# A change to a kernel

A Trainium2 kernel in raw Bass. Each change is traced through the code before it is run; then its result is given, and at the end why.

## The inputs

From the reference program:

~~~python
kernel_name = 'mk_adaln_d1_jaxref_r4_bd0e4c'
~~~

The reference program's inputs, by name, type and shape:

~~~text
L0_attn_hidden_states: float32 [4, 1024, 256]
L0_attn_Wq: float32 [256, 256]
L0_attn_Wk: float32 [256, 256]
L0_attn_Wv: float32 [256, 256]
L0_attn_Wg: float32 [256, 256]
L0_attn_Wo: float32 [256, 256]
L0_attn_lepe_w: float32 [256, 1, 5]
L0_attn_lepe_b: float32 [256]
L0_ffn_router_weight: float32 [32, 256]
L0_ffn_e_score_bias: float32 [32]
L0_ffn_gate_up_proj: float32 [32, 256, 256]
L0_ffn_down_proj: float32 [32, 256, 128]
L0_ffn_shared_gate_w: float32 [256, 256]
L0_ffn_shared_up_w: float32 [256, 256]
L0_ffn_shared_down_w: float32 [256, 256]
L0_c: float32 [4, 256]
L0_wmod: float32 [256, 1536]
~~~

## The kernel

This version passes the check below. Parts that the changes do not touch are left out, as marked.

~~~python
from contextlib import ExitStack
import numpy as np
import concourse.bass as bass
from concourse import mybir
F32 = mybir.dt.float32
I32 = mybir.dt.int32
U32 = mybir.dt.uint32
ALU = mybir.AluOpType
ACT = mybir.ActivationFunctionType
AX_X = mybir.AxisListType.X
PE, DVE, ACTE, SP = mybir.EngineType.PE, mybir.EngineType.DVE, mybir.EngineType.Activation, mybir.EngineType.SP
P = 128
B, S, D = 4, 1024, 256
H, DK = 8, 32
HW = DK // 2
C = D // P
HC = H // C
TILES = S // P
HALF = 512
HALVES = S // HALF
TPH = HALF // P
KW = P + HC
VW = KW
WIDE = TPH - 1
PAIRS = TILES // 2
T = B * S
NT = T // P
TAPS = 5
PAD = TAPS // 2
E, I, TOPK = 32, 128, 6
WCOLS = C * 2 * I + D
DOWN = C * 2 * I
MOD = 6 * D
EPS = 1e-5
GATE_MIN = 0.25
NORM_MIN = 1e-12
SENTINEL, MARK = -3e38, -2e38
RSQRT_SEED = float(0x5F3759DF)
ROW = D + 2 * E
REGION = T + P
BLOCKS = T * TOPK // P + E
OUT_ROWS = TOPK * T
BUF = 8
ROUNDS = BLOCKS // BUF
FIN = 4
AHEAD = 16
BY_PE = [[4, 5] if n in (0, 4) else [3, 4, 5] for n in range(8)]
BY_DVE = [[k for k in range(TOPK) if k not in by_pe] for by_pe in BY_PE]
EVERY = 3
LAPS = 2
UNROLL = LAPS * BUF
DUO = 2
DUOS = BLOCKS // DUO
DUOS_OF = UNROLL // DUO
AT_ONCE = 8
OUTS = UNROLL - 2
METAS = UNROLL + BUF
PART = TPH
PARTS = NT // PART
ORDER = [0, 1, PARTS - 2, PARTS - 1] + list(range(2, PARTS - 2))
BEFORE = 6
LAST, AMONG = [BEFORE], [BEFORE + 1]
TAIL = [0, 1, 2, 3, LAST[0], 4, 5] + AMONG
UNIT = PART // 2
UNITS = [(i, n) for i in AMONG for n in range(PART // UNIT)]
assert sorted(TAIL) == list(range(PARTS))
CLEAR = FIN - 1
UNDER = (E - 1) * WCOLS // (PART * D) - CLEAR * TOPK
LATEST = 2
MIDDLE = 3
FULL = (T - S) * TOPK // P - E
assert FULL == BLOCKS // 2 and FULL % UNROLL == 0
FIRST_UNIT = FULL // UNROLL - len(UNITS)
UNIT_LOADS = FIRST_UNIT * LAPS
def adaln_block_kernel(nc, x, w_q, w_k, w_v, w_g, w_o, lepe_w, lepe_b, w_router, e_bias, w_experts,
                       w_sg, w_su, w_sd, c_t, w_mod, rope_dim, consts, rank_consts, out):
    ctx = ExitStack()
    with ctx:
        def sb(name, shape, dt=F32):
            return ctx.enter_context(nc.sbuf_tensor(name, shape, dt))
        def psum(name, shape):
            return ctx.enter_context(nc.psum_tensor(name, shape, F32))
        def sem(name):
            return ctx.enter_context(nc.semaphore(name))
        rows = nc.dram_tensor("expert_rows", ((E + 1) * REGION, ROW), F32, kind="Internal").ap()
        h2_cols = nc.dram_tensor("h2_cols", (PARTS - 2, P, C, HALF), F32, kind="Internal").ap()
        outs = nc.dram_tensor("expert_outs", (OUT_ROWS, D), F32, kind="Internal").ap()
        gate_rows = nc.dram_tensor("gate_rows", (1, B, 2, D), F32, kind="Internal").ap()
        ps_narrow = psum("ps_narrow", [P, 2, 512])
        ps_wide = psum("ps_wide", [P, 2, 2, 512])
        ps_kv = psum("ps_kv", [P, C, 512])
        x2 = sb("x2", [P, NT, D])
        mod_row = sb("mod_row", [P, B, 2, D])
        cst = sb("cst", [P, 2 * P + HC])
        ident = cst[:, 0:P]
        kv_mask = cst[:, P:2 * P + HC]
        rcst = sb("rcst", [P, 2 * P + E + TILES + BLOCKS + 1])
        before = rcst[:, 0:P]
# ... lines 99 to 114 left out
        ARENA = 40544
# ... lines 116 to 131 left out
        at[0] = 0
        fin = [[take(PART, D) for _ in range(TOPK)] for _ in range(FIN)]
        assert at[0] <= wall_end and 0 < UNDER < TOPK
        at[0] = 0
        wq = take(C, D)
# ... lines 137 to 143 left out
        EARLY = at[0] // WCOLS
# ... lines 145 to 188 left out
        FIRST_AT, SECOND_AT = [0, 0, 1, 3], 2
# ... lines 190 to 203 left out
        tab_of = [take(3, FULL, overlay=left_at, rows_=1), take(3, FULL, overlay=counted_at, rows_=1)]
        started = take(FULL, overlay=counted_at + 3 * FULL, rows_=E)
        assert left_at + 3 * FULL <= left_at + TILES * (E + 2) + TILES * 8
        routing_end, at[0] = at[0], routing_at
        xbt = take(2, DUO * C * P)
        hid = take(2, DUO * P)
        blocks_end = at[0]
        at[0] = max(at[0], routing_end, blocks_end + C * HALF)
        wsg = take(C, D)
        wsu = take(C, D)
        wsd = take(C, D)
        ring_at = at[0]
        xb = take(BUF, ROW)
        hrow_even = take(TILES, ROW, overlay=ring_at)
        assert BUF == TILES
        at[0] = max(at[0], ring_at + 2 * C * HALF)
        hrows = [hrow_even, hrow_odd]
        LATE_AT = h1_at - C * HALF
        LATE = E - LATE_AT // WCOLS
        late = [take(C, HALF, overlay=LATE_AT + i * C * HALF) for i in range(3)]
        xb_end = take(BUF, ROW, overlay=hrow_at)
        in_ranks = take(C, HALF, overlay=blocks_end)
        tail_at = at[0]
        tail_in = [take(C, HALF) for _ in range(2)]
        yb_second = take(OUTS - BUF, D, overlay=tail_at)
        yb = [(yb_second if u // BUF else yb_first)[:, u % BUF, :] for u in range(OUTS)]
        rope_at = at[0]
        in_rope = take(HALF)
        unit_mid = take(C, UNIT * P, overlay=tail_at + (OUTS - BUF) * D)
        in_two = [rcst[:, 0:HALF], in_rope]
        shared_in = ([late[2], late[1]] + [h2t[:, :, hf * HALF:(hf + 1) * HALF] for hf in range(HALVES)]
                     + [tail_in[0], h2t[:, :, 0:HALF], in_ranks, None])
        shared_cols = [[i[:, c, :] for c in range(C)] if i is not None else in_two for i in shared_in]
        mid = ([late[0], late[2]] + [take(C, HALF, overlay=h2_at + i * C * HALF) for i in range(2)]
               + [tail_in[1], tail_in[0], take(C, HALF, overlay=h2_at)])
        rope_rows = take(2, TILES, HW, overlay=rope_at)
        moments = take(TPH, 6, overlay=rope_at + 2 * TILES * HW)
        mean_var = take(TPH, 2, overlay=rope_at + 2 * TILES * HW + TPH * 6)
        slots_i = [sb(f"slot_i{n}", [P, TILES, TOPK], U32) for n in range(2)]
        spare_v, spare_a = sb("spare_v", [P, 1]), sb("spare_a", [P, 4])
        meta = sb("meta", [P, METAS, 2])
        meta_i = meta[:].bitcast(U32)
        s_w_mod, s_w_proj, s_w = sem("s_modulation_in"), sem("s_projections_in"), sem("s_weights_in")
        s_x_first, s_x_rest = [sem(f"s_x_first_in{hf}") for hf in range(HALVES)], sem("s_x_rest_in")
        s_w_gates, s_xhat_v = sem("s_gates_in"), sem("s_xhat_by_vector")
        s_stored = sem("s_padding_block_and_h2_stored")
        s_scat = [sem(f"s_rows_scattered{b}") for b in range(B)]
        s_pad = sem("s_padding_written")
        s_wall = sem("s_experts_in")
        s_shared_in = sem("s_shared_weights_in")
        s_h2p = {i: sem(f"s_h2_part_in{i}") for i in range(PARTS) if i not in (2, 3)}
        s_out = sem("s_out_written")
        s_cond, s_mod_sums = sem("s_condition_silu"), sem("s_modulation_summed")
        s_gates, s_gates_out = sem("s_gates_bounded"), sem("s_gates_stored")
        s_mod_row, s_bcol = sem("s_mod_rows"), sem("s_mod_columns")
        s_rs = sem("s_inverse_roots")
        s_pad_row = sem("s_pad_row")
        s_link = sem("s_dve_link")
        s_means = [sem("s_means1"), sem("s_means2")]
        s_squares = [sem("s_squares1"), sem("s_squares2")]
        s_xhat = sem("s_xhat")
        s_tr = sem("s_transposed")
        s_h1 = sem("s_h1_copied")
        s_kvt, s_kvc = sem("s_v_turned"), sem("s_v_copied")
        s_ropet, s_rope = sem("s_rope_turned"), sem("s_rope_copied")
        s_qkp, s_vp, s_gp = sem("s_qk_projected"), sem("s_vt_projected"), sem("s_g_projected")
        s_qk, s_qkread, s_vt, s_g = sem("s_qk_rotated"), sem("s_qk_read"), sem("s_vt_copied"), sem("s_g_copied")
        s_vsum = sem("s_v_summed")
        s_kv = sem("s_kv_summed")
        s_kvm = sem("s_kv_masked")
        s_num, s_att = sem("s_num_and_den_summed"), sem("s_attended_rows")
        s_attt, s_vrow, s_vrowc = sem("s_attended_turned"), sem("s_mean_v_in_rows"), sem("s_mean_v_copied")
        s_o = sem("s_o_gated")
        s_wo = sem("s_o_projected")
        s_wg = sem("s_wo_gated")
        s_x2 = sem("s_x2_added")
        s_xhat2 = sem("s_xhat2")
        s_tr2, s_h2t = sem("s_h2_transposed"), sem("s_h2t_copied")
        s_lg, s_lgm, s_exp = sem("s_logits"), sem("s_logits_shifted"), sem("s_exp")
        s_conv = sem("s_convolved")
        s_tap, s_hrow = sem("s_first_tap"), sem("s_rows_copied")
        s_rowt = sem("s_rows_turned")
        s_mask, s_rank, s_taken, s_slot = sem("s_chosen"), sem("s_ranked"), sem("s_ranks_taken"), sem("s_slots")
        s_sg, s_sgs = sem("s_shared_gate"), sem("s_shared_silu")
        s_su, s_sm = sem("s_shared_up"), sem("s_shared_mid")
        s_sd, s_sx = sem("s_shared_down"), sem("s_shared_added")
        s_ug, s_us, s_uu = sem("s_unit_gate"), sem("s_unit_silu"), sem("s_unit_up")
        s_um, s_ud, s_ux = sem("s_unit_mid"), sem("s_unit_down"), sem("s_unit_added")
        s_cnt, s_nb, s_end, s_cmp, s_find = (sem("s_counted"), sem("s_blocks_of"), sem("s_ends"), sem("s_compared"),
                                             sem("s_found"))
        s_table = sem("s_table")
        s_xb = [sem(f"s_block_in{i}") for i in range(BUF)]
        s_xb_end = [sem(f"s_last_block_in{i}") for i in range(BUF)]
        s_xbt, s_xbc = sem("s_block_transposed"), sem("s_block_copied")
        s_gu, s_hs, s_hm = sem("s_gate_up"), sem("s_silu"), sem("s_mid")
        s_meta = sem("s_weights_and_rows_kept")
        s_wgu = sem("s_block_weights_copied")
        s_y, s_yc = sem("s_down"), sem("s_down_weighted")
        s_put = [sem(f"s_outputs_put{i}") for i in range(UNROLL)]
        s_fin = [sem(f"s_outputs_in{i}") for i in range(PARTS)]
        s_fin_end = sem("s_latest_outputs_in")
        s_fin_pe = [sem(f"s_outputs_in_for_tensor{i}") for i in range(PARTS)]
        s_acc, s_read, s_res = sem("s_planes_summed"), sem("s_planes_read"), sem("s_result")
        summed = [ps_narrow, ps_kv]
        block = ctx.enter_context(nc.Block())
        x_v = x.rearrange("b (t p) d -> b p t d", p=P)
        out_v = out.rearrange("b (t p) d -> p (b t) d", p=P)
        GATES = 2 * D
        MOD_LOADS = [(ct, c_t), (wmod[:, :, 0:GATES], w_mod[:, :, 0:GATES])]
        PROJ_LOADS = [(cst[:], consts[:, 0:2 * P + HC]), (wq, w_q), (wk, w_k)]
        GATE_LOADS = [(rdim, rope_dim), (wv, w_v), (wg, w_g), (wmod[:, :, GATES:], w_mod[:, :, GATES:])]
        LOADS = [(rcst[:], rank_consts), (wo, w_o), (lw, lepe_w), (lb, lepe_b), (wr, w_router), (ebias, e_bias)]
        SHARED_LOADS = [(wsg, w_sg), (wsu, w_su), (wsd, w_sd)]
        WAIT_MOD, WAIT_PROJ, WAIT_W = 16 * len(MOD_LOADS), 16 * len(PROJ_LOADS), 16 * len(LOADS)
        WAIT_GATES = 16 * len(GATE_LOADS)
        def rounds(engine, body):
            body(0, True, False, True)
            for b in range(1, B - 1):
                body(b, True, True, True)
            body(B - 1, True, True, False)
            body(B, False, True, False)
        def out_banks(hf):
            return ps_kv[:] if hf else ps_wide[:, 0]
        def row_bank(p):
            return ps_narrow[:, 1 if p in (0, 3) else 0]
        def experts_from(engine, j):
            return nc.values_load_multi_w_load_instructions(
                table[0:1, 0, j:j + AT_ONCE], engines=(engine,), min_val=0, max_val=E - 1,
                skip_runtime_bounds_check_because="the table's experts are kept under E when it is made")[1]
        def unit_at(p):
            n = p // DUOS_OF - FIRST_UNIT
            return n if 0 <= n < len(UNITS) else None
        def gate_up_bank(p):
            return ps_kv[:, 1] if p % 3 == 2 else ps_wide[:, 0, p % 3]
        @block.sync
        def _(sp):
            for hf in range(HALVES):
                sp.dma_start(x2[:, hf * TPH:(hf + 1) * TPH, :], x_v[0][:, hf * TPH:(hf + 1) * TPH, :]).then_inc(s_x_first[hf], 16)
            for dst, src in MOD_LOADS:
                sp.dma_start(dst, src).then_inc(s_w_mod, 16)
            for dst, src in PROJ_LOADS:
                sp.dma_start(dst, src).then_inc(s_w_proj, 16)
            for dst, src in GATE_LOADS:
                sp.dma_start(dst, src).then_inc(s_w_gates, 16)
            for dst, src in LOADS:
                sp.dma_start(dst, src).then_inc(s_w, 16)
            for b in range(1, B):
                sp.dma_start(x2[:, b * TILES:(b + 1) * TILES, :], x_v[b]).then_inc(s_x_rest, 16)
            sp.wait_ge(s_gates, 1)
            sp.dma_start(gate_rows[0], gates4).then_inc(s_gates_out, 16)
            sp.wait_ge(s_gates_out, 16)
            sp.dma_start(mod_row[:], gate_rows.to_broadcast([P, B, 2, D])).then_inc(s_mod_row, 16)
            sp.wait_ge(s_pad_row, 1)
            sp.dma_start(rows[E * REGION:E * REGION + P, :], pad_row[:]).then_inc(s_stored, 16)
            def keep_h2(b):
                sp.wait_ge(s_h2t, (b + 1) * PAIRS)
                for hf in range(HALVES):
                    sp.dma_start(h2_cols[b * HALVES + hf], h2t[:, :, hf * HALF:(hf + 1) * HALF]).then_inc(s_stored, 16)
            for dst, src in SHARED_LOADS:
                sp.dma_start(dst, src).then_inc(s_shared_in, 16)
            def load_h2(i):
                if shared_in[i] is not None:
                    sp.dma_start(shared_in[i], h2_cols[ORDER[i]]).then_inc(s_h2p[i], 16)
                else:
                    for c in range(C):
                        sp.dma_start(shared_cols[i][c], h2_cols[ORDER[i]][:, c, :]).then_inc(s_h2p[i], 16)
            for b in range(B - 1):
                keep_h2(b)
            sp.wait_ge(s_stored, 16 + 16 * (B - 1) * HALVES)
            sp.wait_ge(s_gp, B * HALVES)
            load_h2(0)
            load_h2(1)
            load_h2(4)
            sp.wait_ge(s_kv, B)
            sp.wait_ge(s_conv, B)
            for e in range(EARLY):
                sp.dma_start(wall[:, e], w_experts[:, e]).then_inc(s_wall, 16)
            sp.wait_ge(s_x2, B * HALVES)
            for e in range(EARLY, E - LATE):
                sp.dma_start(wall[:, e], w_experts[:, e]).then_inc(s_wall, 16)
            sp.wait_ge(s_sd, 2)
            for e in range(E - LATE, E):
                sp.dma_start(wall[:, e], w_experts[:, e]).then_inc(s_wall, 16)
            sp.wait_ge(s_su, 3)
            load_h2(5)
            def write_padding(e):
                first = nc.values_load(pad_at[0:1, e:e + 1], engines=(SP,), min_val=0, max_val=E * REGION - P,
                                       skip_runtime_bounds_check_because="an expert has no more rows than there are tokens")
                sp.dma_start(rows[bass.ds(first, P), :], pad_row[:]).then_inc(s_pad, 16)
            def first_row_of(j):
                return nc.values_load(table[0:1, 1, bass.ds(j, 1)], engines=(SP,), min_val=0, max_val=E * REGION,
                                      skip_runtime_bounds_check_because="rows are kept within the padding block when the table is made")
            def load_blocks(g, first_round):
                at_rows = nc.values_load_multi_w_load_instructions(
                    table[0:1, 1, g * BUF:(g + 1) * BUF], engines=(SP,), min_val=0, max_val=E * REGION,
                    skip_runtime_bounds_check_because="rows are kept within the padding block when the table is made")[1]
                for u in range(BUF):
                    j = g * BUF + u
                    at_row = at_rows[u]
                    if not first_round and u % DUO == 0:
                        sp.wait_ge(s_meta, (j - BUF) // DUO + 1)
                    sp.dma_start(xb[:, u, :], rows[bass.ds(at_row, P), :]).then_inc(s_xb[u], 16)
            HALFWAY = FULL // BUF
            PADS = 3
            first_padded = HALFWAY - -(-E // PADS)
            sp.wait_ge(s_table, 1)
            for b in range(B - 1):
                sp.wait_ge(s_scat[b], 16 * TILES * TOPK)
            load_blocks(0, True)
            for g in range(1, HALFWAY):
                load_blocks(g, False)
                if g == UNIT_LOADS:
                    sp.wait_ge(s_table, 3)
                    for i in AMONG:
                        load_h2(i)
                at_expert = (g - first_padded) * PADS
                if 0 <= at_expert < E:
                    if at_expert == 0:
                        sp.wait_ge(s_table, 2)
                    for e in range(at_expert, min(at_expert + PADS, E)):
                        write_padding(e)
            sp.wait_ge(s_table, 3)
            sp.wait_ge(s_pad, 16 * E)
            sp.wait_ge(s_scat[B - 1], 16 * TILES * TOPK)
            load_blocks(HALFWAY, False)
            written = []
            def load_ahead(u):
                sp.dma_start(xb_end[:, u, :], rows[bass.ds(first_row_of(BLOCKS - BUF + u), P), :]).then_inc(s_xb_end[u], 16)
                for n in range(2 * u, 2 * u + 2):
                    written.append(sp.value_load(put_at[0:1, 1, n:n + 1], min_val=16 * HALFWAY // LAPS, max_val=16 * ROUNDS // LAPS))
            EARLY_IN = len(LAST)
            for g in range(HALFWAY + 1, HALFWAY + 1 + BUF):
                load_blocks(g, False)
                load_ahead(g - HALFWAY - 1)
                if g == HALFWAY + 1:
                    sp.wait_ge(s_ud, len(UNITS))
                if g - HALFWAY - 1 < EARLY_IN:
                    load_h2(LAST[g - HALFWAY - 1])
            for g in range(HALFWAY + 1 + BUF, ROUNDS - 1):
                load_blocks(g, False)
            def load_plane(n, k):
                first = ORDER[TAIL[n]] * PART * P
                landed = s_fin_pe[n] if k in BY_PE[n] else s_fin_end if (n, k) == (PARTS - 1, LATEST) else s_fin[n]
                sp.dma_start(fin[n % FIN][k], outs[k * T + first:k * T + first + PART * P, :].rearrange(
                    "(p t) d -> p t d", p=P)).then_inc(landed, 16)
            def wait_read(n, k):
                if k in BY_PE[n]:
                    sp.wait_ge(s_acc, n + 1)
                elif k:
                    sp.wait_ge(s_read, n + 1)
                else:
                    sp.wait_ge(s_res, n + 1)
            for u in range(UNROLL):
                sp.wait_ge(s_put[u], written[u])
            for n in range(CLEAR):
                for k in BY_PE[n] + BY_DVE[n]:
                    load_plane(n, k)
            for k in range(UNDER):
                load_plane(CLEAR, k)
            sp.wait_ge(s_y, DUOS)
            for k in range(UNDER, TOPK):
                load_plane(CLEAR, k)
            for n in range(FIN, PARTS):
                for k in BY_PE[n] + [k for k in (3, 1, 0, LATEST) if k not in BY_PE[n]]:
                    wait_read(n - FIN, k)
                    load_plane(n, k)
            for u in range(UNROLL):
                sp.wait_ge(s_put[u], 16 * ROUNDS // LAPS)
        @block.gpsimd
        def _(pool):
            last_row = nc.gpsimd.to_reg(E * REGION - 1)
            last_out = nc.gpsimd.to_reg(OUT_ROWS - 1)
            def scatter_row(b, n):
                t, k = n // TOPK, n % TOPK
                nc.gpsimd.indirect_dma_start(rows, bass.IndirectOffsetOnAxis(ap=slots_i[b % 2][:, t, k:k + 1], axis=0),
                                             hrows[b % 2][:, t, :], None, bounds_check=last_row,
                                             oob_is_err=True).then_inc(s_scat[b], 16)
            def scatter_rows(b, first, end):
                for n in range(first, end):
                    scatter_row(b, n)
            def wait_rows(b):
                pool.wait_ge(s_slot, b + 2)
                pool.wait_ge(s_hrow, 1 + (b + 1) * PAIRS)
            for b in range(B - 1):
                wait_rows(b)
                scatter_rows(b, 0, TILES * TOPK)
            wait_rows(B - 1)
            scatter_rows(B - 1, 0, 3)
            pool.wait_ge(s_sd, BEFORE - 1)
            scatter_rows(B - 1, 3, 6)
            pool.wait_ge(s_su, BEFORE)
            scatter_rows(B - 1, 6, 9)
            pool.wait_ge(s_sd, BEFORE)
            scatter_rows(B - 1, 9, 11)
            pool.wait_ge(s_gu, 1)
            scatter_rows(B - 1, 11, 14)
            pool.wait_ge(s_gu, 2)
            scatter_rows(B - 1, 14, AHEAD)
            for j in range(BLOCKS):
                u = j % UNROLL
                pool.wait_ge(s_yc, j + 1)
                nc.gpsimd.indirect_dma_start(outs, bass.IndirectOffsetOnAxis(ap=meta_i[:, j % METAS, 1:2], axis=0),
                                             yb[j % OUTS], None, bounds_check=last_out,
                                             oob_is_err=False).then_inc(s_put[u], 16)
                n = AHEAD + j // EVERY
                if j % EVERY == EVERY - 1 and n < TILES * TOPK:
                    scatter_row(B - 1, n)
        @block.scalar
        def _(act):
            act.wait_ge(s_slot, 1)
            nc.scalar.activation(spare_a[:, 1:2], spare_a[:, 3:4], ACT.Silu)
            def alone(n):
                nc.scalar.copy(spare_a[:, n:n + 1], spare_a[:, 3:4])
            def shared_silu(i):
                act.wait_ge(s_sg, i + 1)
                nc.scalar.activation(mid[i], ps_wide[:, 0], ACT.Silu).then_inc(s_sgs, 1)
            def norm_sums(norm, b, dump):
                at_norm = slice(SECOND_AT * TILES, (SECOND_AT + 1) * TILES) if norm else slice(
                    FIRST_AT[b] * TILES, (FIRST_AT[b] + 1) * TILES)
                neg_mean, squares = neg_means[:, at_norm], sq[:, at_norm]
                for t in range(TILES):
                    if norm == 1 and t % TPH == 0:
                        act.wait_ge(s_x2, b * HALVES + t // TPH + 1)
                        alone(t // TPH)
                    elif t == 0:
                        alone(0)
                    last = nc.scalar.activation(dump[:, t:t + 1, :], x2[:, b * TILES + t:b * TILES + t + 1, :], ACT.Identity,
                                                scale=-1.0 / D, accum_out=neg_mean[:, t:t + 1])
                last.then_inc(s_means[norm], 1)
                if norm and b == B - 1:
                    shared_silu(0)
                act.wait_ge(s_means[norm], b + 1)
# ... lines 536 to 540 left out
            def first_norm(b):
                act.wait_ge(s_rs, b + 1)
                act.wait_ge(s_qk, b * 4)
                scaled(xhat, b, FIRST_AT[b], s_xhat)
            def second_norm(b):
                act.wait_ge(s_rs, b + 3)
                scaled(h2, b, SECOND_AT, s_xhat2)
            def scaled(to, b, at_norm, done):
                for t in range(TILES):
                    col = slice(at_norm * TILES + t, at_norm * TILES + t + 1)
                    last = nc.scalar.activation(to[:, t:t + 1, :], x2[:, b * TILES + t:b * TILES + t + 1, :], ACT.Identity,
                                                bias=shifts[:, col], scale=rs_y[:, col])
                    if t % 2:
                        last.then_inc(done, 1)
# ... lines 555 to 574 left out
            def body(b, front, back, follows):
                def copy_h1(b, p):
                    act.wait_ge(s_tr, b * PAIRS + p + 1)
                    for c in range(C):
                        last = nc.scalar.activation(h1t[:, c, p * 2 * P:(p + 1) * 2 * P],
                                                    ps_narrow[:, p % 2, c * 2 * P:(c + 1) * 2 * P], ACT.Identity,
                                                    bias=mod_col[:, c, b:b + 1], scale=mod_col[:, C + c, b:b + 1])
                    last.then_inc(s_h1, 1)
                def copy_v(hf):
                    act.wait_ge(s_kvt, b * HALVES + hf + 1)
                    nc.scalar.copy(v_sb[:, hf * TPH:(hf + 1) * TPH, :, 0:P],
                                   ps_kv[:].rearrange("p a (t c n) -> p (a t) c n", c=C, n=P)).then_inc(s_kvc, 1)
                def copy_vt(hf, banks):
                    act.wait_ge(s_vp, b * HALVES + hf + 1)
                    for c in range(C):
                        last = nc.scalar.activation(vt[:, c, PAD + hf * HALF:PAD + (hf + 1) * HALF], banks[:, c],
                                                    ACT.Identity, accum_out=vsum_h[:, c, hf:hf + 1])
                    last.then_inc(s_vt, 1)
                def copy_g(hf, banks):
                    act.wait_ge(s_gp, b * HALVES + hf + 1)
                    nc.scalar.copy(gt[:, :, hf * HALF:(hf + 1) * HALF], banks[:]).then_inc(s_g, 1)
                if b == 0:
                    act.wait_ge(s_bcol, 1)
                    for p in range(PAIRS):
                        copy_h1(0, p)
                    act.wait_ge(s_ropet, 1)
                    nc.scalar.copy(rope_rows.rearrange("p i t n -> p (i t n)"), ps_kv[:, 0, 0:2 * TILES * HW]).then_inc(s_rope, 1)
                    nc.scalar.activation(spare_a[:, 1:2], spare_a[:, 3:4], ACT.Exp)
                a = b - 1
                def first_tap():
                    act.wait_ge(s_vt, b * HALVES + HALVES)
                    for c in range(C):
                        last = nc.scalar.activation(lepe[:, c], vt[:, c, 0:S], ACT.Identity, bias=lb[:, c:c + 1],
                                                    scale=lw[:, c, 0:1])
                        last.then_inc(s_tap, 1)
                def copy_h2(p):
                    if p == 0:
                        act.wait_ge(s_stored, 16 + a * (16 * HALVES))
                        act.wait_ge(s_bcol, 2)
                    act.wait_ge(s_tr2, a * PAIRS + p + 1)
                    for c in range(C):
                        last = nc.scalar.activation(h2t[:, c, p * 2 * P:(p + 1) * 2 * P],
                                                    ps_narrow[:, p % 2, c * 2 * P:(c + 1) * 2 * P], ACT.Identity,
                                                    bias=mod_col[:, 2 * C + c, a:a + 1], scale=mod_col[:, 3 * C + c, a:a + 1])
                    last.then_inc(s_h2t, 1)
                def copy_vrow():
                    act.wait_ge(s_vrow, b + 1)
                    nc.scalar.copy(vrows[:, :, 0:P], ps_wide[:, 0 if back else 1, 0, 0:D].rearrange("p (c n) -> p c n", c=C)).then_inc(s_vrowc, 1)
                def exponentials():
                    act.wait_ge(s_lgm, b)
                    nc.scalar.activation(prob, logit, ACT.Exp).then_inc(s_exp, 1)
                def copy_rows(p):
                    if p == 0 and a >= 2:
                        act.wait_ge(s_scat[a - 2], 16 * TILES * TOPK)
                    act.wait_ge(s_rowt, a * PAIRS + p + 1)
                    nc.scalar.copy(hrows[a % 2][:, 2 * p:2 * p + 2, 0:D],
                                   row_bank(p).rearrange("p (t d) -> p t d", d=D)).then_inc(s_hrow, 1)
                if back:
                    act.wait_ge(s_squares[0], min(b + 2, B))
                    norm_sums(1, a, h2)
                if front and not back:
                    act.wait_ge(s_x_rest, 16 * (B - 1))
                    norm_sums(0, 1, hrow_even[:, :, 0:D])
                    copy_vt(0, ps_kv)
                    copy_vt(1, ps_wide[:, 0])
                    act.wait_ge(s_w, WAIT_W)
                    first_tap()
                    copy_v(0)
                    copy_g(0, ps_wide[:, 0])
                    copy_v(1)
                    copy_vrow()
                    act.wait_ge(s_squares[0], 2)
                    norm_sums(0, 2, hrow_even[:, :, 0:D])
                if back:
                    second_norm(a)
                    if not front:
                        shared_silu(1)
                    copy_h2(0)
                    copy_h2(1)
                    if front:
                        copy_vt(0, ps_kv)
                    copy_h2(2)
                    copy_h2(3)
                if front and back:
                    copy_vt(1, ps_wide[:, 0])
                    first_tap()
                    copy_v(0)
                    copy_v(1)
                    copy_g(0, ps_wide[:, 1])
                    copy_vrow()
                if back:
                    exponentials()
                    copy_rows(0)
                    copy_rows(1)
                if follows:
                    first_norm(b + 1)
                if back:
                    copy_rows(2)
                if front and not back:
                    copy_g(1, ps_narrow)
# ... lines 675 to 690 left out
            def copy_rows_of(p):
                act.wait_ge(s_xbt, p + 1)
                nc.scalar.copy(xbt[:, p % 2, :], ps_narrow[:, p % 2]).then_inc(s_xbc, 1)
            def silu(p):
                if p < 2:
                    act.wait_ge(s_gu, p + 1)
                else:
                    act.wait_ge(s_y, p - 1)
                nc.scalar.activation(hid[:, p % 2, :], gate_up_bank(p)[:, 0:DUO * P], ACT.Silu).then_inc(s_hs, 1)
            expert = {}
            def copy_weights(p):
                for j in range(p * DUO, (p + 1) * DUO):
                    if j % AT_ONCE == 0:
                        expert.update(zip(range(j, j + AT_ONCE), experts_from(ACTE, j)))
                    last = nc.scalar.copy(wgu[:, j % 4:j % 4 + 1, :], wall[:, bass.ds(expert[j], 1), 0:DOWN])
                return last
            def unit_silu(n):
                act.wait_ge(s_ug, n + 1)
                nc.scalar.activation(unit_mid, ps_kv[:, 0].rearrange("p (c n) -> p c n", c=C), ACT.Silu).then_inc(s_us, 1)
# ... lines 710 to 724 left out
            def put_out(n, at, end, results):
                act.wait_ge(s_res, results)
                tiles = slice(ORDER[TAIL[n]] * PART + at, ORDER[TAIL[n]] * PART + end)
                act.dma_start(out_v[:, tiles, :], x2[:, tiles, :]).then_inc(s_out, 16)
# ... lines 729 to 735 left out
        def _(pe):
# ... lines 737 to 744 left out
            def mod_rows():
                pe.wait_ge(s_rope, 1)
                for n, gate in enumerate((2, 5)):
                    for c in range(C):
                        last = mm(ps_kv[0:B, 0, n * D:(n + 1) * D], sc[:, c, :], wmod[:, c, gate * D:(gate + 1) * D],
                                  start=(c == 0), stop=(c == C - 1))
                last.then_inc(s_mod_sums, 1)
            def second_columns():
                for m in range(2 * C):
                    for c in range(C):
                        first = 3 * D + m * P
                        last = mm(ps_narrow[:, 1, m * B:(m + 1) * B], wmod[:, c, first:first + P], sc[:, c, :],
                                  start=(c == 0), stop=(c == C - 1))
                last.then_inc(s_mod_sums, 1)
            def shared(w, i, slot, done):
                for m in range(C):
                    for c in range(C):
                        last = mm(ps_wide[:, slot, m], w[:, c, m * P:(m + 1) * P], shared_cols[i][c],
                                  start=(c == 0), stop=(c == C - 1))
                last.then_inc(done, 1)
# ... lines 765 to 773 left out
            def shared_up(i):
                if i:
                    pe.wait_ge(s_sm, i)
                shared(wsu, i, 1, s_su)
# ... lines 778 to 788 left out
            def shared_down_onto(i, into):
                pe.wait_ge(s_sm, i + 1)
                for t in range(PART):
                    for c in range(C):
                        last = mm(into[:, t // 2, (t % 2) * D:(t % 2 + 1) * D], mid[i][:, c, t * P:(t + 1) * P],
                                  wsd[:, c, :], start=False, stop=(t % 2 == 1 and c == C - 1))
                return last
            def count(late_half, ps):
                pe.wait_ge(s_slot, B + late_half)
                last = mm(ps[0:E, 0:1], seen[:], ones[:, 0:1], start=True, stop=True)
                if late_half:
                    last = mm(ps[0:1, E:2 * E], ones[:, 0:1], seen[:], start=True, stop=True)
                last.then_inc(s_cnt, 1)
            def starts(late_half, ps):
                pe.wait_ge(s_nb, late_half + 1)
                last = mm(ps[0:E, 1:2], before[0:E, 0:E], ecol[:, 4 * late_half:4 * late_half + 1], start=True, stop=True)
                if late_half:
                    last = mm(ps[0:1, 2:3], ones[0:E, 0:1], ecol[:, 4:5], start=True, stop=True)
                last.then_inc(s_end, 1)
            def find(late_half, ps):
                pe.wait_ge(s_cmp, late_half + 1)
                mm(ps[0:1, P:P + FULL], ones[0:E, 0:1], ended, start=True, stop=True)
                if late_half:
                    mm(ps[0:1, 2 * P:2 * P + FULL], ecol[:, 3:4], ended, start=True, stop=False)
                    last = mm(ps[0:1, 2 * P:2 * P + FULL], ecol[:, 6:7], started, start=False, stop=True)
                else:
                    last = mm(ps[0:1, 2 * P:2 * P + FULL], ecol[:, 0:1], ended, start=True, stop=True)
                last.then_inc(s_find, 1)
            def body(b, front, back, follows):
                a = b - 1
                def turn(src, ready, done, first, p):
                    pe.wait_ge(ready, first + p + 1)
                    for i in range(2):
                        for c in range(C):
                            last = nc.tensor.transpose(ps_narrow[:, p % 2, c * 2 * P + i * P:c * 2 * P + (i + 1) * P],
                                                       src[:, 2 * p + i, c * P:(c + 1) * P], ident)
                    last.then_inc(done, 1)
                def turn_v(hf):
                    for i in range(TPH):
                        cols = slice(PAD + (hf * TPH + i) * P, PAD + (hf * TPH + i + 1) * P)
                        for c in range(C):
                            at_col = (i % 2) * D + c * P
                            last = nc.tensor.transpose(ps_kv[:, i // 2, at_col:at_col + P], vt[:, c, cols], ident)
                    last.then_inc(s_kvt, 1)
                def turn_h2(p):
                    if p >= 2:
                        pe.wait_ge(s_h2t, a * PAIRS + p - 1)
                    elif front:
                        pe.wait_ge(s_h1, b * PAIRS + 3 + p)
                    turn(h2, s_xhat2, s_tr2, a * PAIRS, p)
# ... lines 839 to 858 left out
                def project(w, rhs, hf, banks, done):
                    for m in range(C):
                        for c in range(C):
                            last = mm(banks[:, m], w[:, c, m * P:(m + 1) * P], rhs[:, c, hf * HALF:(hf + 1) * HALF],
                                      start=(c == 0), stop=(c == C - 1))
                    last.then_inc(done, 1)
# ... lines 865 to 886 left out
                def rank():
                    pe.wait_ge(s_mask, b)
                    pe.wait_ge(s_hrow, 1 + a * PAIRS + (1 if front else PAIRS))
                    mm(ps_narrow[:, 1, 0:TILES * E], before, mask, start=True, stop=False)
                    mm(ps_narrow[:, 1, 0:TILES * E], ones, seen[:, None, :].to_broadcast([P, TILES, E]), start=False, stop=False)
                    for t in range(1, TILES):
                        last = mm(ps_narrow[:, 1, t * E:TILES * E], ones, mask[:, 0:TILES - t, :], start=False, stop=(t == TILES - 1))
                    last.then_inc(s_rank, 1)
                def numerators(hf):
                    for i in range(TPH):
                        tok = slice((hf * TPH + i) * P, (hf * TPH + i + 1) * P)
                        for c in range(C):
                            to = ps_wide[:, hf, c, i * KW:(i + 1) * KW] if i < WIDE else ps_kv[:, hf, c * KW:(c + 1) * KW]
                            last = mm(to, qt[:, c, tok], kvk[:, c, :], start=True, stop=True)
                    last.then_inc(s_num, 1)
                def turn_attended(hf):
# ... lines 903 to 1002 left out
                if front:
# ... lines 1004 to 1007 left out
                    for c in range(C):
                        last = mm(ps_wide[:, 1 if first else 0, 0, c * P:(c + 1) * P], vneg[:, c:c + 1].to_broadcast([P, P]), ident, start=True, stop=True)
                    last.then_inc(s_vrow, 1)
                    for c in range(C):
# ... lines 1012 to 1081 left out
            def down(p):
                pe.wait_ge(s_hm, p + 1)
                for i in range(DUO):
# ... lines 1085 to 1087 left out
                    last = mm(ps_wide[:, 1, p % 2, i * D:(i + 1) * D], hid[:, p % 2, i * P:(i + 1) * P],
                              wall[:, bass.ds(expert[j], 1), DOWN:DOWN + D], start=True, stop=True)
                last.then_inc(s_y, 1)
            def unit_side(w, n, done):
                i, at = UNITS[n]
                for m in range(C):
                    for c in range(C):
                        last = mm(ps_kv[:, 0, m * UNIT * P:(m + 1) * UNIT * P], w[:, c, m * P:(m + 1) * P],
                                  shared_cols[i][c][:, at * UNIT * P:(at + 1) * UNIT * P], start=(c == 0), stop=(c == C - 1))
                last.then_inc(done, 1)
# ... lines 1098 to 1106 left out
            def unit_up(n):
                pe.wait_ge(s_us, n + 1)
                unit_side(wsu, n, s_uu)
            def unit_down(n):
                pe.wait_ge(s_um, n + 1)
                for t in range(UNIT):
                    for c in range(C):
                        last = mm(ps_kv[:, 0, t * D:(t + 1) * D], unit_mid[:, c, t * P:(t + 1) * P], wsd[:, c, :],
                                  start=(c == 0), stop=(c == C - 1))
                last.then_inc(s_ud, 1)
# ... lines 1117 to 1161 left out
            def shared_gate_up(i):
                shared_gate(i)
                shared_up(i)
# ... lines 1165 to 1173 left out
        def _(dve):
            v = nc.vector
            linked = [0]
            def link(ins):
                ins.then_inc(s_link, 1)
                linked[0] += 1
                dve.wait_ge(s_link, linked[0])
            def alone():
                v.memset(spare_v[:], 0.0)
# ... lines 1183 to 1223 left out
            def bound_gates():
                dve.wait_ge(s_mod_sums, 2)
                link(v.tensor_copy(gates4, ps_kv[0:B, 0, :].rearrange("p (n d) -> p n d", d=D)))
                link(v.tensor_scalar(signs4, gates4, 0.0, 2.0, ALU.is_ge, ALU.mult))
                link(v.scalar_tensor_tensor(gates4, gates4, -1.0, gates4, ALU.mult, ALU.max))
                link(v.tensor_scalar(gates4, gates4, GATE_MIN, None, ALU.max))
                v.scalar_tensor_tensor(gates4, signs4, -1.0, gates4, ALU.add, ALU.mult).then_inc(s_gates, 1)
            def second_columns():
                dve.wait_ge(s_mod_sums, 3)
                sums = ps_narrow[:, 1, 0:2 * C * B].rearrange("p (m b) -> p m b", b=B)
                v.tensor_copy(mod_col[:, 2 * C:3 * C, :], sums[:, 0:C])
                v.tensor_scalar(mod_col[:, 3 * C:4 * C, :], sums[:, C:2 * C], 1.0, None, ALU.add).then_inc(s_bcol, 1)
            def gate_of(n):
                return mod_row[:, n * PART // TILES, 1:2, :].to_broadcast([P, PART, D])
            def shared_mid(i):
                dve.wait_ge(s_sgs, i + 1)
                dve.wait_ge(s_su, i + 1)
                v.tensor_tensor(mid[i], mid[i], ps_wide[:, 1], ALU.mult).then_inc(s_sm, 1)
            def shared_add(i):
                dve.wait_ge(s_sd, i + 1)
                by_tile = ps_kv[:].rearrange("p a (t d) -> p (a t) d", d=D)
                part = x2[:, ORDER[i] * PART:(ORDER[i] + 1) * PART, :]
                link(v.tensor_tensor(by_tile, by_tile, gate_of(ORDER[i]), ALU.mult))
                v.tensor_tensor(part, part, by_tile, ALU.add).then_inc(s_sx, 1)
            def body(b, front, back, follows):
# ... lines 1249 to 1267 left out
                        dve.wait_ge(s_tr, b * PAIRS + PAIRS)
                    if not is_q:
                        rotate_rows(hf, slot, n)
                        return
                    v.tensor_tensor(straight, ps_wide[:, slot], rdim[:, 0:1, cols].to_broadcast([P, C, HALF]), ALU.mult)
                    v.tensor_tensor(turned, ps_wide[:, slot], rdim[:, 1:2, cols].to_broadcast([P, C, HALF]),
                                    ALU.mult).then_inc(s_qkread, 1)
                    dve.wait_ge(s_qkread, b * 4 + n)
                    for c in range(C):
                        of_chunk = slice(c * HC * HW, (c + 1) * HC * HW)
                        v.tensor_tensor(qt[0:P // 2, c, cols], straight[of_chunk, 0], turned[of_chunk, 1], ALU.subtract)
                        last = v.tensor_tensor(qt[P // 2:P, c, cols], straight[of_chunk, 1], turned[of_chunk, 0], ALU.add)
                    last.then_inc(s_qk, 1)
                def add_o(hf):
                    dve.wait_ge(s_wo, b * HALVES + hf + 1)
                    part = x2[:, bass.ds(b * TILES + hf * TPH, TPH), :]
                    v.tensor_tensor(part, part, out_banks(hf).rearrange("p a (t d) -> p (a t) d", d=D), ALU.add).then_inc(s_x2, 1)
                def softmax():
                    dve.wait_ge(s_lg, b)
                    lg = ps_narrow[:, 0, 0:TILES * E].rearrange("p (t e) -> p t e", e=E)
                    link(v.tensor_reduce(mx, lg, AX_X, ALU.max))
                    v.tensor_tensor(logit, lg, mx[:, :, None].to_broadcast(wide), ALU.subtract).then_inc(s_lgm, 1)
                def choose():
                    dve.wait_ge(s_exp, b)
                    link(v.tensor_reduce(psm, prob, AX_X, ALU.add))
                    link(v.reciprocal(psm, psm))
                    link(v.tensor_tensor(prob, prob, psm[:, :, None].to_broadcast(wide), ALU.mult))
                    link(v.tensor_tensor(score[:, :, 0:E], prob, ebias[:, None, :].to_broadcast(wide), ALU.add))
                    alone()
                    for t in range(TILES):
                        last = v.max(top8[:, t, :], score[:, t, 0:E])
                    link(last)
                    link(v.memset(top8[:, :, TOPK:8], SENTINEL))
                    alone()
                    for t in range(TILES):
                        last = v.match_replace(left[:, t, :], top8[:, t, :], score[:, t, :], MARK)
                    link(last)
                    v.tensor_scalar(mask, left[:, :, 0:E], MARK, None, ALU.is_equal).then_inc(s_mask, 1)
                def take_ranks():
                    dve.wait_ge(s_rank, b)
                    v.tensor_tensor(comb, ps_narrow[:, 1, 0:TILES * E].rearrange("p (t e) -> p t e", e=E),
                                    base1[:, None, :].to_broadcast(wide), ALU.add).then_inc(s_taken, 1)
                    dve.wait_ge(s_taken, b + 1)
                    link(v.tensor_tensor(comb, comb, mask, ALU.mult))
                def slots():
                    if a >= 2:
                        dve.wait_ge(s_scat[a - 2], 16 * TILES * TOPK)
                    slot_i = slots_i[a % 2]
                    link(v.tensor_reduce(seen_here[:], mask.rearrange("p t e -> p e t"), AX_X, ALU.add))
                    v.tensor_tensor(seen[:], seen[:], seen_here[:], ALU.add)
                    for t in range(TILES):
                        last = v.max(slot8[:, t, :], comb[:, t, :])
                    link(last)
                    v.tensor_scalar(slot_i[:, :, 0:TOPK], slot8[:, :, 0:TOPK], -1.0, None, ALU.add)
                    link(v.tensor_tensor(comb, prob, mask, ALU.mult))
                    link(v.tensor_reduce(psm, comb, AX_X, ALU.add))
                def rows_of_slots():
                    hrow = hrows[a % 2]
                    link(v.tensor_scalar(psm, psm, NORM_MIN, None, ALU.max))
                    link(v.reciprocal(psm, psm))
                    pairs = hrow[:, :, D:ROW].rearrange("p t (e n) -> p t e n", n=2)
                    v.tensor_tensor(pairs[:, :, :, 0], comb, psm[:, :, None].to_broadcast(wide), ALU.mult)
                    link(v.tensor_tensor_scan(planes.rearrange("p t e -> p (t e)"), not_first.rearrange("p t e -> p (t e)"),
                                              mask.rearrange("p t e -> p (t e)"), 0.0, ALU.mult, ALU.add))
                    link(v.scalar_tensor_tensor(pairs.bitcast(U32)[:, :, :, 1], planes, float(T), tok[:, :, None].to_broadcast(wide),
                                                ALU.mult, ALU.add))
                    v.tensor_scalar(tok, tok, float(S), None, ALU.add).then_inc(s_slot, 1)
                def convolve_by_chunk(taps):
                    for c in range(C):
                        dve.wait_ge(s_tap, b * C + c + 1)
                        for j in taps:
                            link(v.scalar_tensor_tensor(lepe[:, c], vt[:, c, j:j + S], lw[:, c, j:j + 1], lepe[:, c],
                                                        ALU.mult, ALU.add))
                def convolve(taps):
                    for j in taps:
                        for c in range(C):
                            last = v.scalar_tensor_tensor(lepe[:, c], vt[:, c, j:j + S], lw[:, c, j:j + 1], lepe[:, c],
                                                          ALU.mult, ALU.add)
                        if j < TAPS - 1:
                            link(last)
                        else:
                            last.then_inc(s_conv, 1)
                def mask_kv():
                    dve.wait_ge(s_vrowc, b + 1)
                    dve.wait_ge(s_kv, b + 1)
                    for c in range(C):
                        last = v.scalar_tensor_tensor(kvk[:, c, :], vrows[:, c, :], ps_kv[:, c, P:P + 1], ps_kv[:, c, 0:KW],
                                                      ALU.mult, ALU.add)
                    link(last)
                    last = v.tensor_tensor(kvk, kvk, kv_mask[:, None, :].to_broadcast([P, C, KW]), ALU.mult)
                    last.then_inc(s_kvm, 1)
                def attend(hf):
                    dve.wait_ge(s_num, b * HALVES + hf + 1)
# ... lines 1361 to 1383 left out
                def gate_projection():
                    v.tensor_tensor(wo_g, wo, mod_row[:, b:b + 1, 0, :].to_broadcast([P, C, D]), ALU.mult).then_inc(s_wg, 1)
                def sum_v():
                    dve.wait_ge(s_vt, (b + 1) * HALVES)
                    link(v.tensor_tensor(vsum, vsum_h[:, :, 0], vsum_h[:, :, 1], ALU.add))
                    v.tensor_scalar(vneg, vsum, -1.0 / S, None, ALU.mult).then_inc(s_vsum, 1)
# ... lines 1390 to 1392 left out
                if first:
                    dve.wait_ge(s_w_gates, WAIT_GATES)
                    rotate(0, 0, 1, True)
                    dve.wait_ge(s_rope, 1)
                    rotate(0, 1, 2, False)
# ... lines 1398 to 1404 left out
                    rotate(1, 0, 3, False)
                    rotate(1, 1, 4, True)
                    dve.wait_ge(s_squares[0], 2)
                    inverse_roots(0, 1)
# ... lines 1409 to 1418 left out
                elif hurry:
                    rotate(0, 0, 1, True)
                    dve.wait_ge(s_squares[1], b)
                    if follows:
                        dve.wait_ge(s_squares[0], b + 2)
                    inverse_roots(SECOND_AT - (b == 1), SECOND_AT + 1 + (b == 2))
                    rotate(0, 1, 2, False)
                    rotate(1, 0, 3, True)
                    rotate(1, 1, 4, False)
                    gate_projection()
# ... lines 1429 to 1506 left out
            def middle(p):
                dve.wait_ge(s_hs, p + 1)
                v.tensor_tensor(hid[:, p % 2, :], hid[:, p % 2, :], gate_up_bank(p)[:, DUO * P:2 * DUO * P],
                                ALU.mult).then_inc(s_hm, 1)
# ... lines 1511 to 1529 left out
            def unit_multiply(n):
                dve.wait_ge(s_uu, n + 1)
                v.tensor_tensor(unit_mid, unit_mid, ps_kv[:, 0].rearrange("p (c n) -> p c n", c=C), ALU.mult).then_inc(s_um, 1)
# ... lines 1533 to 1566 left out
            def add_planes(n):
                planes = [k for k in BY_DVE[n] if (n, k) != (PARTS - 1, LATEST)]
                dve.wait_ge(s_fin[n], 16 * len(planes))
                f = fin[n % FIN]
                for k in planes[1:]:
                    link(v.tensor_tensor(f[0], f[0], f[k], ALU.add))
# ... lines 1573 to 1601 left out
def kernel(**inputs):
    import concourse.bacc as bacc
    from concourse.bass_utils import run_bass_kernel_spmd
    def get(name):
        return np.asarray(inputs[name])
    def columns(w):
        return np.ascontiguousarray(w.T.reshape(-1, P, w.shape[0]).transpose(1, 0, 2))
    def by_feature(a):
        return np.ascontiguousarray(a.reshape(C, P, -1).transpose(1, 0, 2))
# ... lines 1611 to 1617 left out
    rope_dim = np.ascontiguousarray(np.tile(cos_sin.transpose(2, 0, 1), (H, 1, 1)))
# ... lines 1619 to 1649 left out
    args = [nc.dram_tensor(name, a.shape, mybir.dt.from_np(a.dtype), kind="ExternalInput").ap() for name, a in arrays.items()]
    out = nc.dram_tensor("out", (B, S, D), F32, kind="ExternalOutput").ap()
# ... lines 1652 to 1655 left out
~~~

## The check

Each version is built for the chip and then run in the instruction-level simulator with its race detector on. The run must end, and the outputs must be finite and agree with the reference within bounds. A version can fail by a data race, a semaphore race, a deadlock, NaN or inf, wrong values, a read of memory that it has not written, or a refusal by the build. The simulator fills memory that was never written with NaN and refuses most reads of bytes that still belong to an earlier tile. The race detector takes semaphore waits and drains, with what follows from them, as order. Queue order serves between TensorE's matmuls and transposes, except in the row-tile case below; on another engine it does not order a compute instruction's write after an earlier compute instruction's read, whatever the distance. It also counts as data races, when nothing orders them, two engines on one PSUM bank and 32-partition quadrant, reads included; two matmuls from different row tiles of one tiling mode into one bank and quadrant; and two Pool instructions in which different Q7 cores both read or both write the same 16 partitions, the cores being counted from each operand's start partition. A wait on an engine's compute instruction covers its earlier compute instructions. Most reads of SBUF or PSUM bytes last written under another tensor's name are refused, padding included.

## Change 1, to the kernel above

~~~diff
--- before.py
+++ after.py
@@ -47,6 +47,8 @@
 BY_PE = [[4, 5] if n in (0, 4) else [3, 4, 5] for n in range(8)]
 BY_DVE = [[k for k in range(TOPK) if k not in by_pe] for by_pe in BY_PE]
 EVERY = 3
+FLIGHT = 4
+LANDINGS = TILES * TOPK // FLIGHT
 LAPS = 2
 UNROLL = LAPS * BUF
 DUO = 2
@@ -247,7 +249,7 @@
         s_x_first, s_x_rest = [sem(f"s_x_first_in{hf}") for hf in range(HALVES)], sem("s_x_rest_in")
         s_w_gates, s_xhat_v = sem("s_gates_in"), sem("s_xhat_by_vector")
         s_stored = sem("s_padding_block_and_h2_stored")
-        s_scat = [sem(f"s_rows_scattered{b}") for b in range(B)]
+        s_scat = [sem(f"s_rows_scattered{i}") for i in range(FLIGHT)]
         s_pad = sem("s_padding_written")
         s_wall = sem("s_experts_in")
         s_shared_in = sem("s_shared_weights_in")
@@ -322,6 +324,9 @@
                 body(b, True, True, True)
             body(B - 1, True, True, False)
             body(B, False, True, False)
+        def wait_scattered(engine, b):
+            for i in range(FLIGHT):
+                engine.wait_ge(s_scat[i], 16 * LANDINGS * (b + 1))
         def out_banks(hf):
             return ps_kv[:] if hf else ps_wide[:, 0]
         def row_bank(p):
@@ -408,7 +413,7 @@
             first_padded = HALFWAY - -(-E // PADS)
             sp.wait_ge(s_table, 1)
             for b in range(B - 1):
-                sp.wait_ge(s_scat[b], 16 * TILES * TOPK)
+                wait_scattered(sp, b)
             load_blocks(0, True)
             for g in range(1, HALFWAY):
                 load_blocks(g, False)
@@ -424,7 +429,7 @@
                         write_padding(e)
             sp.wait_ge(s_table, 3)
             sp.wait_ge(s_pad, 16 * E)
-            sp.wait_ge(s_scat[B - 1], 16 * TILES * TOPK)
+            wait_scattered(sp, B - 1)
             load_blocks(HALFWAY, False)
             written = []
             def load_ahead(u):
@@ -475,9 +480,12 @@
             last_out = nc.gpsimd.to_reg(OUT_ROWS - 1)
             def scatter_row(b, n):
                 t, k = n // TOPK, n % TOPK
+                nth = b * TILES * TOPK + n
+                if nth >= FLIGHT:
+                    pool.wait_ge(s_scat[nth % FLIGHT], 16 * (nth // FLIGHT))
                 nc.gpsimd.indirect_dma_start(rows, bass.IndirectOffsetOnAxis(ap=slots_i[b % 2][:, t, k:k + 1], axis=0),
                                              hrows[b % 2][:, t, :], None, bounds_check=last_row,
-                                             oob_is_err=True).then_inc(s_scat[b], 16)
+                                             oob_is_err=True).then_inc(s_scat[nth % FLIGHT], 16)
             def scatter_rows(b, first, end):
                 for n in range(first, end):
                     scatter_row(b, n)
@@ -625,7 +633,7 @@
                     nc.scalar.activation(prob, logit, ACT.Exp).then_inc(s_exp, 1)
                 def copy_rows(p):
                     if p == 0 and a >= 2:
-                        act.wait_ge(s_scat[a - 2], 16 * TILES * TOPK)
+                        wait_scattered(act, a - 2)
                     act.wait_ge(s_rowt, a * PAIRS + p + 1)
                     nc.scalar.copy(hrows[a % 2][:, 2 * p:2 * p + 2, 0:D],
                                    row_bank(p).rearrange("p (t d) -> p t d", d=D)).then_inc(s_hrow, 1)
@@ -1311,7 +1319,7 @@
                     link(v.tensor_tensor(comb, comb, mask, ALU.mult))
                 def slots():
                     if a >= 2:
-                        dve.wait_ge(s_scat[a - 2], 16 * TILES * TOPK)
+                        wait_scattered(dve, a - 2)
                     slot_i = slots_i[a % 2]
                     link(v.tensor_reduce(seen_here[:], mask.rearrange("p t e -> p e t"), AX_X, ALU.add))
                     v.tensor_tensor(seen[:], seen[:], seen_here[:], ALU.add)
~~~

### Trace

1. The hunks in the diff's order.
   - Constants: `FLIGHT = 4` and `LANDINGS = TILES * TOPK // FLIGHT` are added.
   - Semaphores: `s_scat` changes from one per batch (B = 4) to one per flight slot (FLIGHT = 4).
   - Helper: `wait_scattered(engine, b)` waits on all four semaphores for `16 * LANDINGS * (b + 1)`.
   - SP: the waits for batches 0 to 2 before `load_blocks(0, True)`, and the wait for batch 3 before `load_blocks(HALFWAY, False)`, use the helper.
   - Pool: `scatter_row` computes `nth`, waits on `s_scat[nth % FLIGHT]` from nth = 4 on, and increments that same semaphore.
   - ACT: `copy_rows` uses the helper for `a - 2`.
   - DVE: `slots` uses the helper for `a - 2`.
   - No buffer, bank, shape or slice changes.

2. Names and constants. S = 1024 gives TILES = 8, and TOPK = 6, so one batch has 48 scatters and LANDINGS = 48 // 4 = 12 with no remainder. TILES and TOPK are defined above the new lines. Four semaphores replace four, so the total is unchanged. The name `s_rows_scattered{i}` stays unique for i = 0..3. `wait_scattered` is defined beside `rounds`, before the engine bodies, and each call passes an object that already had `wait_ge` called on it (`sp`, `act`, `dve`).

3. The numbering `nth = b * TILES * TOPK + n`. Does the issue order match it? Pool issues batches 0, 1 and 2 with n = 0..47, so nth = 0..143. Batch 3 issues n = 0..2, 3..5, 6..8, 9..10, 11..13 and 14..15, which is nth = 144..159. The block loop then issues `n = AHEAD + j // EVERY` at j % 3 == 2: j = 2 gives n = 16, j = 5 gives 17, and j = 95 gives 16 + 31 = 47. At j = 98, n = 48 fails `n < TILES * TOPK`. So nth runs 0..191 once each, in rising order.

4. Pool waits by hand.
   - nth = 0..3: no wait, and each increments its own semaphore to 16.
   - nth = 4: waits `s_scat[0] >= 16`, which is scatter 0 landed, then brings it to 32.
   - nth = 7: waits `s_scat[3] >= 16`.
   - nth = 48, first of batch 1: index 0, waits 16 * 12 = 192. The earlier users of index 0 are 0, 4, ..., 44, twelve of them, 192.
   - nth = 101: index 1, waits 16 * 25 = 400. The earlier users are 1, 5, ..., 97, twenty-five of them, 400.
   - nth = 191: index 3, waits 16 * 47 = 752, and leaves 768.

   Every threshold equals exactly what has been issued before on that semaphore. None needs the increment of the scatter it stands in front of, so no wait blocks itself.

5. Can different increments meet one wait? The Trainium skill's DMA page warns that two DMAs in flight on one semaphore can fill each other's count, since each engine posts its own +1. Here Pool issues scatter nth only after `s_scat[nth % FLIGHT]` has reached the full count of scatter nth - 4. One semaphore therefore has at most one scatter in flight, and the k-th group of 16 comes wholly after the k-1-th. The four concurrent scatters sit on four different semaphores. The serialising wait is issued by the same queue that issues the next DMA, which is the form that page asks for.

6. Consumers' thresholds. After batch b, each semaphore has received 12 * (b + 1) scatters, so `16 * LANDINGS * (b + 1)` = 192, 384, 576, 768. 48 * b is a multiple of 4, so each batch starts at index 0 and spreads evenly. Could a scatter of batch b + 1 stand in for a missing one of batch b? On index i the first scatter of the next batch is issued only after all the earlier ones on index i have landed. The value 192 * (b + 1) is thus reached by the last scatter of batch b on i and by nothing else. A value already above the threshold still means the same thing. All four indices are waited on, so all 48 scatters are covered.

7. Reuse of `hrows` and `slots_i`. At a = 2, ACT overwrites `hrows[0][:, ..., 0:D]` after waiting for 192 on all four, which covers batch 0, the last readers of `hrows[0]`. At a = 3 the threshold is 384, covering batch 1 and `hrows[1]`. DVE waits for the same values before writing `slot_i` (`slots_i[a % 2]`), and the `hrow[:, :, D:ROW]` writes in `rows_of_slots` come behind that wait on DVE. The covered set is the same as the old per-batch wait gave, or more.

8. SP's reads of `rows` and reuse of `xb`. `hrow_even` overlays `ring_at`, the place of `xb`. Before `load_blocks(0, True)` SP passes 192, 384 and 576 on all four, so batch 2, the last reader of `hrow_even`, has landed, and the rows of batches 0..2 are in DRAM. Batch 3 may already push values above 576, but 576 needs batch 2 complete on each index. `xb_end` overlays `hrow_at`; its loads follow `wait_scattered(sp, B - 1)` at 768, after every reader. The loads from block 112 on also follow it.

9. Does the extra blocking on Pool close a cycle? Pool now waits for landings only, and a scatter that has been issued depends on no later instruction of any engine. DVE at a = 2 waits for batch 0; Pool issues batch 0 after `s_slot >= 2` and `s_hrow >= 5`, both earlier than a = 2. DVE at a = 3 waits for batch 1 likewise. In the block loop, SP needs 768 before block 112. Pool's last scatter is at j = 95, needing `s_yc >= 96`, fed by blocks 0..95 that SP loads in the rounds below HALFWAY = 112 // 8 = 14. The new wait there is for 752, a scatter issued at about j = 83. No cycle appears.

10. Does the new wait come between `s_put` steps harmfully? It comes after the output scatter of block j has been issued and only delays block j + 1. `yb` and `meta` reuse depends on `s_put` counts, whose code is unchanged. A delay changes no count.

11. Legality of the new instructions. Each is a plain semaphore wait, with values up to 768, the value that the old `s_scat` waits used. Two waits in a row already occur in `wait_rows`. The indirect DMA operands and bounds are untouched, and no cross-core Pool access is added.

12. Left-out lines. Some engine parts are not printed (`body`, `close`, `sum_planes` and others). The printed ones hold no remaining use of the old per-batch indexing: SP twice, ACT, DVE and Pool are all converted.

13. Weighing. No fault was found. The riskiest new access is a shared semaphore carrying scatters of several batches, where one batch could fill another's count. It is closed by `pool.wait_ge(s_scat[nth % FLIGHT], 16 * (nth // FLIGHT))` before each issue, together with the even 12-per-batch split. The forecast is that the version passes, with the same data movement and less scatter overlap.

Verdict before the run: it passes the check (chance of passing: 95 in 100).

### Result

The version passed the check. It also gave the right result on a Trainium2 chip.

## Why change 1 passed

A near version failed with a semaphore race:

~~~text
SemaphoreRace: Pool (I-2370) waits for semaphore $109 s_rows_scattered0 >= 16, which can be met by Pool (I-2366) (incremented it to 16) and also by Pool (I-2368) (incremented it to 48): on hardware the wait may pass after either.
~~~

From that version to this one (the hunks that bear on the fault; 4 others are left out):

~~~diff
--- before.py
+++ after.py
@@ -48,5 +48,6 @@
 BY_DVE = [[k for k in range(TOPK) if k not in by_pe] for by_pe in BY_PE]
 EVERY = 3
-FLIGHT = 3
+FLIGHT = 4
+LANDINGS = TILES * TOPK // FLIGHT
 LAPS = 2
 UNROLL = LAPS * BUF
@@ -249,5 +250,5 @@
         s_w_gates, s_xhat_v = sem("s_gates_in"), sem("s_xhat_by_vector")
         s_stored = sem("s_padding_block_and_h2_stored")
-        s_scat = [sem(f"s_rows_scattered{b}") for b in range(B)]
+        s_scat = [sem(f"s_rows_scattered{i}") for i in range(FLIGHT)]
         s_pad = sem("s_padding_written")
         s_wall = sem("s_experts_in")
@@ -324,4 +325,7 @@
             body(B - 1, True, True, False)
             body(B, False, True, False)
+        def wait_scattered(engine, b):
+            for i in range(FLIGHT):
+                engine.wait_ge(s_scat[i], 16 * LANDINGS * (b + 1))
         def out_banks(hf):
             return ps_kv[:] if hf else ps_wide[:, 0]
@@ -477,7 +481,10 @@
             def scatter_row(b, n):
                 t, k = n // TOPK, n % TOPK
+                nth = b * TILES * TOPK + n
+                if nth >= FLIGHT:
+                    pool.wait_ge(s_scat[nth % FLIGHT], 16 * (nth // FLIGHT))
                 nc.gpsimd.indirect_dma_start(rows, bass.IndirectOffsetOnAxis(ap=slots_i[b % 2][:, t, k:k + 1], axis=0),
                                              hrows[b % 2][:, t, :], None, bounds_check=last_row,
-                                             oob_is_err=True).then_inc(s_scat[b], 16)
+                                             oob_is_err=True).then_inc(s_scat[nth % FLIGHT], 16)
             def scatter_rows(b, first, end):
                 for n in range(first, end):
@@ -488,8 +495,5 @@
             for b in range(B - 1):
                 wait_rows(b)
-                for n in range(TILES * TOPK):
-                    if n >= FLIGHT:
-                        pool.wait_ge(s_scat[b], 16 * (n - FLIGHT + 1))
-                    scatter_row(b, n)
+                scatter_rows(b, 0, TILES * TOPK)
             wait_rows(B - 1)
             scatter_rows(B - 1, 0, 3)
~~~

The easiest place to break is the throttle before each scatter. Every semaphore now has one scatter in flight: `pool.wait_ge(s_scat[nth % FLIGHT], 16 * (nth // FLIGHT))` stands before the DMA that increments the same semaphore. For nth = 4 it asks 16 of `s_scat[0]`, and only scatter 0 has been issued there.

The near version put all of batch 0 on `s_scat[0]` and waited for `16 * (n - FLIGHT + 1)`. At n = 3 with `FLIGHT = 3` that is 16, while scatters 0, 1 and 2 may all be in flight, together worth 48. The message says so: `>= 16` can be met by I-2366 (to 16) and by I-2368 (to 48), likely scatters 0 and 2.

The rule comes from the message and from the Trainium skill's DMA page: two DMAs in flight on one semaphore can fill each other's count, so each in-flight slot needs its own where a wait counts only some of them. The near version was not run on a chip. Its consumers waited for all 768, so an early pass would likely only have loosened the throttle.

Consumers stay exact because 48 scatters split into 12 per semaphore. `wait_scattered` asks for 192, 384, 576 and 768 on all four.

The trace in hindsight. The forecast was right. Step 5 decided it, with step 4's counts: each threshold equals everything issued earlier on that semaphore. Step 6 closed the mixing of batches. Recounted: nth = 101 waits for 400, nth = 191 for 752, and the scatter that meets 752 is nth = 187, n = 43, issued at j = 83. Step 8's claim about `hrow_at` and `xb_end` rests on left-out lines, as `hrow_at` is not defined in print; step 12 likewise could not see every engine body. The pass settles both for the simulator, and the right result on the chip agrees.

To carry over. When a limit on DMAs in flight is added by waiting on their completion semaphore, check that every DMA on that semaphore which the wait does not count is ordered after the wait or after the DMAs that it counts. If the DMAs rotate over several semaphores and a consumer needs a whole batch, with one threshold for all of them, check that each batch divides evenly and that the consumer waits on all of them.
